# A change to a kernel

A Trainium2 kernel in raw Bass. Each change is traced through the code before it is run; then its result is given, and at the end why.

## The inputs

From the reference program:

~~~python
kernel_name = 'mk_metaformer_d2_conv_nhwc768_r4_fcccb0'
~~~

The reference program's inputs, by name, type and shape:

~~~text
x: float32 [8, 16, 16, 192]
L0_conv_qkv_w: float32 [576, 192]
L0_conv_qkv_b: float32 [576]
L0_conv_proj_w: float32 [192, 192]
L0_conv_proj_b: float32 [192]
L0_conv_rel_pos_h: float32 [27, 16]
L0_conv_rel_pos_w: float32 [27, 16]
L0_ffn_Wg: float32 [192, 8]
L0_ffn_bg: float32 [8]
L0_ffn_W1: float32 [8, 192, 768]
L0_ffn_b1: float32 [8, 768]
L0_ffn_W2: float32 [8, 768, 192]
L0_ffn_b2: float32 [8, 192]
L1_conv_qkv_w: float32 [144, 48]
L1_conv_proj_w: float32 [192, 192]
L1_conv_proj_b: float32 [192]
L1_ffn_gate_w: float32 [8, 192]
L1_ffn_w1: float32 [8, 192, 768]
L1_ffn_b1: float32 [8, 768]
L1_ffn_w2: float32 [8, 768, 192]
L1_ffn_b2: float32 [8, 192]
~~~

## The kernel

This version passes the check below. Parts that the changes do not touch are left out, as marked.

~~~python
from contextlib import ExitStack
import concourse.bass as bass
from concourse import mybir
F32 = mybir.dt.float32
F32R = mybir.dt.float32r
BF16 = mybir.dt.bfloat16
F16 = mybir.dt.float16
I32 = mybir.dt.int32
ALU = mybir.AluOpType
ACT = mybir.ActivationFunctionType
AX = mybir.AxisListType
P = 128
IMGS, SIDE, C = 8, 16, 192
PIX = SIDE * SIDE
T = IMGS * PIX
TILES = T // P
KC = 96
# ... lines 18 to 21 left out
WS, NH, HD = 14, 12, 16
WA = WS * WS
WAH = WA // 2
NBD = SIDE * (SIDE - WS)
NBC = (SIDE - WS) * WS
# ... lines 27 to 42 left out
DIL = (1, 2, 3)
GRP, GCH = 4, C // 4
SPU = 8
E, F, FT = 8, 768, 768 // P
SLOTS = 42
# ... lines 48 to 51 left out
def build(nc, a, out):
    ctx = ExitStack()
    with ctx:
# ... lines 55 to 64 left out
        qkvd = dram("qkvd", [HD, 3 * len(DIL) * SPU, GRP, PIX])
        y1d = dram("y1d", [GRP * len(DIL) * SPU, PIX, HD])
        x_sb = sb("x_sb", [P, TILES, C])
# ... lines 68 to 87 left out
        qq = sb("qq", [P, 6144], F32R)
        kk = sb("kk", [P, 6144], F32R)
        pk = sb("pk", [P, NH, PADS], F32R)
        nm = sb("nm", [HC, 2, BT], F32R)
        gw = sb("gw", [P, 2, TILES])
        gidx = sb("gidx", [P, SLOTS], I32)
        sidx = sb("sidx", [P, SLOTS], I32)
        gcur = sb("gcur", [P, 3], I32)
        scur = sb("scur", [P, 3], I32)
        te = sb("te", [1, SLOTS], I32)
        rt = sb("rt", [P, 2816])
        totb = sb("totb", [P, 2, P], BF16)
        hotb = sb("hotb", [P, 2 * TILES * E], BF16)
        hotb_v = hotb[:, :].rearrange("p (c e) -> p c e", e=E)
        ROUTE_STEPS = [0]
        ps = ctx.enter_context(nc.psum_tensor("ps", [P, 8, 512], F32))
# ... lines 104 to 110 stand in the diff
        trib, iotb, onesb, iotsb = (CST[n].bitcast(BF16) for n in ("tri", "iot", "ones", "slots"))
        maskb = CST["mask"].bitcast(BF16).rearrange("p (h n) -> p h n", h=2)
        def ar(word, shape, parts=P):
            n = 1
            for s in shape:
                n *= s
            v = arena[0:parts, word:word + n]
            names = "abcd"[:len(shape)]
            if len(shape) > 1:
                v = v.rearrange(f"p ({' '.join(names)}) -> p {' '.join(names)}",
                                **{k: s for k, s in zip(names, shape)})
            return v
# ... lines 123 to 132 left out
        src_hi = ar(0, [3, BT]).bitcast(F32R)
        src_lo = ar(3 * BT, [3, BT]).bitcast(F32R)
        rel_hi = ar(6 * BT, [3, BT]).bitcast(F32R)
        rel_lo = ar(9 * BT, [3, BT]).bitcast(F32R)
        src_w = ar(12 * BT, [3, BT])
        rel_w = ar(15 * BT, [3, BT])
        pa = [ar(9216 + 1144 * i, [2, 2 * WA]) for i in range(EXPS)]
        pb = [ar(9216 + 1144 * i + 784, [3, NB]) for i in range(EXPS)]
        v0 = [ar(16080 + 1020 * i, [5, NH, VW]) for i in range(2)]
        relt = [ar(18120 + 1568 * i, [WS, H0 * WS]) for i in range(2)]
        ck, cq, cpt = ar(9216, [BT]), ar(9728, [BT]), ar(10240, [PADS])
        kq, kx = ar(10480, [NH]), ar(10492, [NH])
# ... lines 145 to 154 left out
        w1a = ar(0, [E, F])
        w1b = ar(E * F, [E, F // 2])
        w2s = ar(E * W1C, [E, FT, C])
        xn2 = w2s[:, E - 2:E].rearrange("p e f c -> p (e f c)")[:, 0:2 * TPB * C]\
            .rearrange("p (u t c) -> p u t c", u=2, t=TPB)
        raw = [ar(E * W1C + (E - 1) * W2C + W2C - (2 - u) * P, [P]) for u in range(2)]
# ... lines 161 to 163 left out
        hidT = [ar(E * F * 3 // 2 + F * r, [FT, P]) for r in range(3)]
# ... lines 165 to 168 left out
        yt = ar(0, [TILES, 2, C])
        q0 = qq[:, :].rearrange("p (c h n) -> p c h n", c=CPB, h=HC)
        k0 = kk[:, :].rearrange("p (c h n) -> p c h n", c=CPB, h=HC)
        S = {}
        def s_(name):
            if name not in S:
                S[name] = sem(name)
            return S[name]
        def blocks_of(v):
            return v.rearrange("p (b i y x) -> p b i y x", b=BLKS, i=2, y=SIDE)
# ... lines 179 to 187 left out
        def ln_moments(v, n, bs):
# ... lines 189 to 201 left out
            nc.vector.tensor_scalar(veps[:, bs[0]:bs[-1] + 1], mv[:, bs[0]:bs[-1] + 1, :, 1], LN_EPS[n], None, ALU.add)\
                .then_inc(s_("ln_eps"), 1)
        def ln_power(pool, n, bs):
            pool.wait_ge(s_("ln_eps"), turn_of(n, bs))
            nc.gpsimd.tensor_tensor(rstd[:, bs[0]:bs[-1] + 1], veps[:, bs[0]:bs[-1] + 1],
                                    CST["power"].unsqueeze(2).broadcast_to([P, len(bs), TPB]), ALU.pow)\
                .then_inc(s_("ln_root"), 1)
        def ln_refine(v, n, bs):
# ... lines 210 to 212 left out
            nc.vector.scalar_tensor_tensor(w, r, -0.5, r, ALU.mult, ALU.mult).then_inc(s_("ln_step"), 1)
            v.wait_ge(s_("ln_step"), turn * 2 - 1)
            nc.vector.tensor_tensor(w, w, e, ALU.mult).then_inc(s_("ln_step"), 1)
            v.wait_ge(s_("ln_step"), turn * 2)
            nc.vector.scalar_tensor_tensor(r, w, 1.5, r, ALU.add, ALU.mult).then_inc(s_("ln_rstd"), 1)
            v.wait_ge(s_("ln_rstd"), turn)
        def normalise_tile(to, b, j):
            return nc.vector.tensor_scalar(to, x_sb[:, b * TPB + j, :], mv[:, b, j, 0:1], rstd[:, b, j:j + 1],
                                           ALU.subtract, ALU.mult)
# ... lines 222 to 227 left out
        def block_scales(v, n, b):
            ln_refine(v, n, range(b, b + 1))
            nc.vector.scalar_tensor_tensor(offset[:, b], mv[:, b, :, 0], -1.0, rstd[:, b], ALU.mult, ALU.mult)\
# ... lines 231 to 239 left out
        def ln_transpose(pe, b):
# ... lines 241 to 243 left out
            for k in range(2):
                for j in range(TPB):
                    last = nc.tensor.transpose(ps[0:KC, b % 2 * 2 + k, j * P:(j + 1) * P],
                                               xn[:, b % 2, j, k * KC:(k + 1) * KC], ident)
# ... lines 248 to 257 left out
        def nx_transpose(pe, l, b):
# ... lines 259 to 268 left out
            for k in range(2):
                for j in range(TPB):
                    last = nc.tensor.transpose(ps[0:KC, nx_bank(l, b) + k, j * P:(j + 1) * P],
                                               x_sb[:, b * TPB + j, k * KC:(k + 1) * KC], ident)
            last.then_inc(s_("nx_transposed"), 1)
        def nx_copy(act, l, b):
# ... lines 275 to 277 left out
            elif l == 0:
                act.wait_ge(s_("misc_full"), FULL["v1", BLKS - 1])
            u = nx_bank(l, b)
            nc.scalar.activation(xnTb[b % 2][:, :, :], ps[0:KC, u:u + 2, :], ACT.Copy).then_inc(s_("nx_copied"), 1)
        def raw_logits(pe, l, b):
            pe.wait_ge(s_("nx_copied"), l * BLKS + b + 1)
            for k in range(2):
                for j in range(TPB):
                    last = nc.tensor.matmul(ps[32 * j:32 * j + E, nx_bank(l, b), 0:P], wg[l][:, k, :],
                                            xnTb[b % 2][:, k, j * P:(j + 1) * P], start=k == 0, stop=k == 1,
                                            skip_group_check=True)
# ... lines 289 to 295 left out
        def router_logits(pe, l, b):
            pe.wait_ge(s_("raw_copied"), l * BLKS + b + 1)
            nc.tensor.transpose(ps[:, LOGITS, b * P:b * P + RAW_ROWS], raw[b % 2][0:RAW_ROWS],
                                ident[0:RAW_ROWS, 0:RAW_ROWS]).then_inc(s_("logits_mm"), 1)
        def window_pieces(s):
            rest = s[:, 2 * WA:BT].rearrange("p (i n) -> p i n", i=2)
            return (s[:, 0:2 * WA].rearrange("p (i y x) -> p i y x", i=2, x=WS),
                    rest[:, :, 0:NBD].rearrange("p i (y x) -> p i y x", x=SIDE - WS),
                    rest[:, :, NBD:NB1].rearrange("p i (y x) -> p i y x", x=WS))
        def natural_pieces(s):
            v = s.rearrange("p (i y x) -> p i y x", i=2, y=SIDE)
            return v[:, :, 0:WS, 0:WS], v[:, :, :, WS:SIDE], v[:, :, WS:SIDE, 0:WS]
# ... lines 308 to 314 left out
        FRONT = ("x0", "x1", "t0", "t2", "r0", "r1", "t1", "r2", "v0", "v1")
        EARLY = ("x0", "x1", "t0", "t2", "r0", "r1", "t1")
        def misc_uses():
            for n, kind in enumerate(FRONT):
                yield kind, 0, n, n
            for n, kind in enumerate(EARLY):
                yield kind, 1, 10 + 2 * n, 10 + 2 * n + (kind == "r0")
            yield "m", 0, 18.5, 18.5
            for b in range(BLKS):
# ... lines 324 to 327 left out
                if b + 1 < BLKS:
                    yield "r2", b + 1, at(0, 2), at(2, 0)
                    yield "v0", b + 1, at(6, 0), at(6, 0)
                    yield "v1", b + 1, at(9, 0), at(9, 0)
                if b + 2 < BLKS:
                    yield "x0", b + 2, at(3, 0), at(3, 0)
# ... lines 334 to 369 left out
        def stores(kind):
            lo, hi = slice(0, H0), slice(H0, NH)
            q_hi, q_lo = slice(0, HD), slice(QLO, QLO + HD)
            k_hi, k_lo = slice(0, HD), slice(HD, 2 * HD)
            rh, rw = slice(QREL, QREL + WS), slice(QREL + WS, QREL + 2 * WS)
            lh, lw = slice(QRELLO, QRELLO + WS), slice(QRELLO + WS, QRELLO + 2 * WS)
# ... lines 376 to 388 left out
        def store(eng, kind, b):
            for to, rows, heads, src, m, p0, p1 in stores(kind):
                eng.dma_start(to[b, rows, heads].rearrange("r h n -> h r n"), src[p0:p1, m].bitcast(F32))\
# ... lines 392 to 396 left out
        def attn0_sync(sp):
            def load(b, cc):
# ... lines 399 to 406 left out
                hs = slice(cc * HC, (cc + 1) * HC)
# ... lines 408 to 492 left out
        def attn0_vector(v):
# ... lines 494 to 507 left out
            def centre_router_weights(bank):
                for l in range(2):
                    sums = ps[0:KC, bank, 5 * KC + l * E:5 * KC + (l + 1) * E].unsqueeze(1).broadcast_to([KC, 2, E])
                    nc.vector.scalar_tensor_tensor(wg[l][:], sums, -1.0 / C, wg[l][:], ALU.mult, ALU.add)\
                        .then_inc(s_("wg_centred"), 1)
            def values(b, g):
# ... lines 514 to 521 left out
                nc.vector.tensor_tensor(v0[b % 2][0:NB, 4, hs, 0:HD],
                                        ps[0:NB, bank, 4 * KC:5 * KC].rearrange("p (h c) -> p h c", c=HD),
                                        bias[0:NB], ALU.add).then_inc(s_("dve_emptied"), 1)
# ... lines 525 to 591 left out
        def attn0_tensor(pe):
            mm = nc.tensor.matmul
# ... lines 594 to 684 left out
            def values_product(n, part):
                b, g = n // (NH // HP), n % (NH // HP)
                pe.wait_ge(s_("os_ready"), n)
                pe.wait_ge(s_(EMPTIED["v1", b][0]), EMPTIED["v1", b][1])
# ... lines 689 to 766 left out
            pe.wait_ge(s_(EMPTIED["v1", 0][0]), EMPTIED["v1", 0][1])
# ... lines 768 to 994 left out
        COLS = 2 * TILES
# ... lines 996 to 1014 left out
        def moe_sync(sp, l):
            if l == 0:
                sp.wait_ge(s_("pv_done"), GROUPS)
            else:
                sp.wait_ge(s_("y1_out"), 16 * 4 * len(DIL))
# ... lines 1020 to 1038 left out
        def moe_vector(v, l):
# ... lines 1040 to 1052 left out
            logits, masked, shifted, place, ex = (tmp(TILES, E) for _ in range(5))
# ... lines 1054 to 1058 left out
            pos, row, tile_, place_, slab = (tmp(COLS) for _ in range(5))
# ... lines 1060 to 1071 left out
            rev = CST["rev"].unsqueeze(1).broadcast_to([P, TILES, E])
# ... lines 1073 to 1076 left out
            step(vec.tensor_tensor(logits, ps[:, LOGITS, :].rearrange("p (t n) -> p t n", t=TILES)[:, :, 0:E],
                                   per_token(rstd[:, :, :].rearrange("p b j -> p (b j)")), ALU.mult))
            step(vec.tensor_tensor(logits, logits, bg[l][:].unsqueeze(1).broadcast_to([P, TILES, E]), ALU.add))
            for k, (src, value) in enumerate(((logits, top), (masked, second))):
                step(vec.tensor_reduce(value, src, AX.X, ALU.max))
                step(vec.tensor_tensor(place, src, per_token(value), ALU.is_equal))
                step(vec.tensor_tensor(place, place, rev, ALU.mult))
                step(vec.tensor_reduce(best, place, AX.X, ALU.max))
                step(vec.tensor_tensor(hot[:, k], place, per_token(best), ALU.is_equal))
                if k == 0:
                    vec.tensor_tensor(shifted, logits, per_token(top), ALU.subtract).then_inc(s_("shifted"), 1)
                    step(vec.scalar_tensor_tensor(masked, hot[:, 0], -1e30, logits, ALU.mult, ALU.add))
# ... lines 1089 to 1092 left out
            step(vec.tensor_scalar(counts.bitcast(I32), ps[:, RANKS, COLS * E:COLS * E + E], float(P - 1), None, ALU.add))
            step(vec.tensor_scalar(counts.bitcast(I32), counts.bitcast(I32), 7, None, ALU.logical_shift_right))
            step(vec.tensor_copy(tiles, counts.bitcast(I32)))
            step(vec.tensor_tensor(below, CST["lt"].rearrange("p (a b) -> p a b", a=E),
                                   tiles.unsqueeze(1).broadcast_to([P, E, E]), ALU.mult))
            step(vec.tensor_reduce(first_tile, below, AX.X, ALU.add))
            vec.tensor_tensor(end, first_tile, tiles, ALU.add)
            step(vec.tensor_scalar(base, first_tile, float(P), None, ALU.mult))
            step(vec.tensor_tensor(slot, ps[:, RANKS, 0:COLS * E].rearrange("p (c e) -> p c e", e=E), per_column(base),
                                   ALU.add))
            step(vec.tensor_tensor(slot, slot, hot_flat, ALU.mult))
            step(vec.tensor_reduce(pos, slot, AX.X, ALU.add))
            step(vec.tensor_copy(row.bitcast(I32), pos))
            vec.tensor_scalar(tile_.bitcast(I32), row.bitcast(I32), 7, None, ALU.logical_shift_right)
            step(vec.tensor_scalar(pos.bitcast(I32), row.bitcast(I32), P - 1, None, ALU.bitwise_and))
            place16 = place_.bitcast(F16)[:, 0:COLS].rearrange("p (q c) -> p q c", c=PIECE)
            slab16 = slab.bitcast(F16)[:, 0:COLS].rearrange("p (q c) -> p q c", c=PIECE)
            vec.tensor_copy(place16.rearrange("p q c -> p (q c)"), pos.bitcast(I32))
# ... lines 1111 to 1115 left out
            vec.tensor_tensor(ids, slots16.unsqueeze(1).broadcast_to([P, PIECES1, SLOTS, PIECE]),
                              slab16.unsqueeze(2).broadcast_to([P, PIECES1, SLOTS, PIECE]), ALU.is_equal)\
# ... lines 1118 to 1120 left out
            vec.tensor_tensor(ids, ids, tok16.unsqueeze(2).broadcast_to([P, PIECES1, SLOTS, PIECE]), ALU.mult)\
# ... lines 1122 to 1124 left out
            step(vec.tensor_tensor(over, CST["iots"][0:1].unsqueeze(2).broadcast_to([1, SLOTS, E - 1]),
                                   end[0:1, 0:E - 1].unsqueeze(1).broadcast_to([1, SLOTS, E - 1]), ALU.is_ge))
            v.wait_ge(s_("tables_mm"), l + 1)
            step(vec.tensor_copy(low, ps[:, TABLES, SLOTS:2 * SLOTS]))
            step(vec.tensor_tensor(table, ps[:, TABLES, 0:SLOTS], low, ALU.add))
            vec.tensor_scalar(gidx[:], table, -1.0, 0.0, ALU.add, ALU.max).then_inc(s_("routed"), 1)
            step(vec.tensor_reduce(owner, over, AX.X, ALU.add))
            vec.tensor_copy(te[:], owner).then_inc(s_("te_ready"), 1)
            step(vec.tensor_scalar(low, low, 0.0, None, ALU.is_gt))
            vec.tensor_scalar(empty, table, 0.0, 4.0 * T, ALU.is_equal, ALU.mult)
            step(vec.scalar_tensor_tensor(twice, table, 2.0, low, ALU.mult, ALU.add))
            step(vec.scalar_tensor_tensor(sidx[:], twice, -2.0, empty, ALU.add, ALU.add))
            v.wait_ge(s_("exp_gates"), l + 1)
            step(vec.tensor_reduce(total, ex, AX.X, ALU.add))
            step(vec.reciprocal(gw[:, 0], total))
            step(vec.tensor_tensor(place, ex, hot[:, 1], ALU.mult))
            step(vec.tensor_reduce(share, place, AX.X, ALU.add))
            step(vec.tensor_tensor(gw[:, 1], share, gw[:, 0], ALU.mult))
            if l == 1:
                step(vec.tensor_tensor(total, gw[:, 0], gw[:, 1], ALU.add))
                step(vec.tensor_scalar(total, total, 1e-9, None, ALU.add))
                step(vec.reciprocal(total, total))
                step(vec.tensor_tensor(gw[:], gw[:], total.unsqueeze(1).broadcast_to([P, 2, TILES]), ALU.mult))
# ... lines 1148 to 1152 left out
            def result(n, trip, r):
# ... lines 1154 to 1156 left out
                vec.tensor_tensor(ys[r], product(r), b2s[:, e, :], ALU.add).then_inc(s_("y_ready"), 1)
# ... lines 1158 to 1188 left out
            for b in range(BLKS):
                v.wait_ge(s_(f"y_in{b}"), 16 * (l + 1))
                for k in range(2):
                    if k:
                        v.wait_ge(s_("first_added"), l * BLKS + b + 1)
                    for t in range(b * TPB, (b + 1) * TPB):
                        last = vec.scalar_tensor_tensor(x_sb[:, t], yt[:, t, k], gw[:, k, t:t + 1], x_sb[:, t],
                                                        ALU.mult, ALU.add)
# ... lines 1197 to 1204 left out
        def moe_tensor(pe, l):
            n0 = l * MT
            mm = nc.tensor.matmul
# ... lines 1208 to 1211 left out
            for _ in range(4):
                mm(ps[:, 2, :], ident, cst[:, 0:BT], start=True, stop=True)
            pe.wait_ge(s_("hot_ready"), l + 1)
            flat = hotb_v.rearrange("p c e -> p (c e)")
            for h in range(2):
                last = mm(ps[:, TOTALS, h:h + 1], flat[:, h * P:(h + 1) * P], onesb[:, 0:1], start=True, stop=True)
            last.then_inc(s_("totals_mm"), 1)
            mm(ps[:, RANKS, 0:COLS * E], trib, flat, start=True, stop=False, skip_group_check=True)
            pe.wait_ge(s_("totals_out"), l + 1)
            for h in range(2):
                last = mm(ps[:, RANKS, 0:COLS * E + E], totb[:, h], maskb[:, h], start=False, stop=h == 1,
                          skip_group_check=True)
            last.then_inc(s_("ranks_mm"), 1)
            for _ in range(6):
                mm(ps[:, 0, :], ident, cst[:, 0:BT], start=True, stop=True)
            for c in range(COLS):
                if c % PIECE == 0:
                    pe.wait_ge(s_("hots_ready"), (l * COLS + c) // PIECE + 1)
                k = c // TILES
                last = mm(ps[:, TABLES, k * SLOTS:(k + 1) * SLOTS], rowhot[:, c // PIECE, :, c % PIECE],
                          ids[:, c // PIECE, :, c % PIECE],
                          start=c % TILES == 0, stop=c % TILES == TILES - 1)
            last.then_inc(s_("tables_mm"), 1)
            for _ in range(4):
                mm(ps[:, 0, :], ident, cst[:, 0:BT], start=True, stop=True)
            def gathered(n, trip, r):
                pe.wait_ge(s_(f"gathered{r}"), (trip + 1 + l * TRIPS) * 16)
                nc.tensor.transpose(arrived(r)[:, 0], xg[r][:, 0:KA], ident)
                nc.tensor.transpose(arrived(r)[:, 1], xg[r][:, KA:2 * P], ident)\
                    .then_inc(s_("trx_done"), 1)
            def upper(n, r, first):
# ... lines 1243 to 1246 left out
                for f in range(FT):
                    last = mm(hidden(r, f), wcura[r][:, f * P:(f + 1) * P], xgT[r][:, 0, :], start=f < 2, stop=False,
                              skip_group_check=True)
                last.then_inc(s_("upper_done"), 1)
            def lower(n, r):
                pe.wait_ge(s_("wcurb_ready"), n + 1)
                for f in range(FT):
                    rows = slice(f % 2 * KB, (f % 2 + 1) * KB)
                    last = mm(hidden(r, f), wcurb[r][rows, f // 2 * P:(f // 2 + 1) * P], xgT[r][rows, 1, :], start=False,
                              stop=f >= FT - 2, skip_group_check=True)
                last.then_inc(s_("up_done"), 1)
            def down(n, r):
                e = pe.value_load(te[0:1, bass.ds(n - n0, 1)], min_val=0, max_val=E - 1)
                pe.wait_ge(s_("hid_ready"), n + 1)
                for f in range(FT):
                    last = mm(product(r), hidT[r][:, f, :], w2s[:, e, f, :], start=f == 0, stop=f == FT - 1)
# ... lines 1263 to 1279 left out
        def moe_scalar(act, l):
# ... lines 1281 to 1284 left out
            act.wait_ge(s_("shifted"), l + 1)
            nc.scalar.activation(rt[:, 4 * TILES * E:5 * TILES * E], rt[:, 2 * TILES * E:3 * TILES * E], ACT.Exp)\
# ... lines 1287 to 1305 left out
        def moe_pool(pool, l):
            def held(kind, before):
                pool.wait_ge(s_(f"held{kind}"), before)
                nc.gpsimd.tensor_tensor(credit[0:1, 12 + kind:13 + kind], credit[0:1, 0:1], credit[0:1, 0:1], ALU.add)\
# ... lines 1310 to 1327 left out
            for b in range(BLKS):
# ... lines 1329 to 1335 left out
                for cols, src in ((slice(0, C), slice(0, C)), (slice(C, 2 * P), slice(KA, C))):
                    pool.dma_start(rows[:, :, cols], normed(1, b)[:, :, src]).then_inc(s_(f"xn_kept{b % 2}"), 16)
# ... lines 1338 to 1355 left out
        QR = SIDE // 4
        QPIX = QR * SIDE
        QKV_UNITS = 12
        NEIGH = [(dy, dx) for dx in (0, -1, 1) for dy in (-1, 0, 1)]
        NN = len(NEIGH)
        LAST_FIRST = range(len(DIL) - 1, -1, -1)
        TERMS = 6
        def position(i):
            return len(DIL) - 1 - i
        def halo(d):
# ... lines 1366 to 1387 stand in the diff
        mx1 = rt[:, 3 * NN * QPIX:3 * NN * QPIX + QPIX]
        sm1 = [rt[:, 3 * NN * QPIX + (1 + i) * QPIX:3 * NN * QPIX + (2 + i) * QPIX] for i in range(3)]
        yT = [rt[0:KC + 1, u * 2 * BT:(u + 1) * 2 * BT].rearrange("p (k n) -> p k n", k=2) for u in range(2)]
        SCORES, SUMS = ((6, 7), (0, 1), (4, 5)), (2, 6, 0)
        def unit_of(t):
# ... lines 1393 to 1396 left out
        STORES = QKV_UNITS // len(DIL)
        def store_qkv(eng, phase):
            for k in range(STORES):
                unit, n = STORES * phase + k, ((2 - phase) * STORES + k) * UNIT
                eng.wait_ge(s_("qkv_staged"), 2 * unit + 2)
                eng.dma_start(qkvd[:, n:n + UNIT].rearrange("c n g x -> c n (g x)"), stage[:, unit])\
                    .then_inc(s_(f"qkv_out{phase}"), 16)
# ... lines 1404 to 1412 stand in the diff
                to = dst[i][quarter * 32:(quarter + 1) * 32, :, row:row + hi - lo, :]
                eng.dma_start(to.rearrange("p c y x -> p c (y x)"), src[:, :, lo * SIDE:hi * SIDE])\
# ... lines 1415 to 1432 stand in the diff
            for i, t in ((1, 0), (1, 1), (2, 2)):
                load_qkv(sp, i, t)
            sp.wait_ge(s_("qkv_out2"), 16 * STORES)
            for i, t in ((0, 0), (0, 1), (1, 2), (0, 2)):
                load_qkv(sp, i, t)
            for i in LAST_FIRST:
                sp.wait_ge(s_("acc_ready"), position(i) + 1)
                for quarter in range(4):
                    dst = y1d.rearrange("(g i b) (q n) c -> i q b g (n c)", i=3, b=SPU, q=4)[i, quarter]
                    sp.dma_start(dst, acc[i][quarter * 32:(quarter + 1) * 32]).then_inc(s_("y1_out"), 16)
            sp.wait_ge(s_("y1_out"), 16 * 12)
            flat = y1d.rearrange("s n c -> (s n c)").rearrange("(t p c) -> p t c", p=P, c=C)
            for b in range(BLKS):
                sp.dma_start(yl[:, b * TPB:(b + 1) * TPB], flat[:, b * TPB:(b + 1) * TPB])\
                    .then_inc(s_(f"yl_in{b}"), 16)
# ... lines 1448 to 1454 stand in the diff
            store_qkv(pool, 2)
        def attn1_vector(v):
            vec = nc.vector
            def shifted(t, i, n):
                d, (dy, dx) = DIL[i], NEIGH[n]
                x0, w = columns(d, dx)
                return t[i][:, :, d + dy * d:d + dy * d + QR, x0 + dx * d:x0 + dx * d + w]
            def in_columns(t, i, n):
                x0, w = columns(DIL[i], NEIGH[n][1])
                return t.rearrange("p c (y x) -> p c y x", x=SIDE)[:, :, :, x0:x0 + w]
            def products(i, col):
                pos = position(i)
                if col == 0:
                    v.wait_ge(s_(f"q_in{i}"), 4 * 16)
# ... lines 1469 to 1477 stand in the diff
            def scores(i):
                pos = position(i)
                v.wait_ge(s_("sc_copied"), pos + 1)
                vec.tensor_reduce(mx1, sc[i].rearrange("p (n x) -> p x n", n=NN), AX.X, ALU.max).then_inc(s_("soft"), 1)
                v.wait_ge(s_("soft"), pos + 1)
                vec.tensor_tensor(by_neighbour(sc[i]), by_neighbour(sc[i]), mx1.unsqueeze(1).broadcast_to([P, NN, QPIX]),
                                  ALU.subtract).then_inc(s_("sc_ready"), 1)
            def weights(i):
                pos = position(i)
                v.wait_ge(s_("ex_ready"), pos + 1)
                vec.tensor_reduce(sm1[i], sc[i].rearrange("p (n x) -> p x n", n=NN), AX.X, ALU.add).then_inc(s_("norm"), 1)
                v.wait_ge(s_("norm"), 3 * pos + 1)
                vec.reciprocal(sm1[i], sm1[i]).then_inc(s_("norm"), 1)
                v.wait_ge(s_("norm"), 3 * pos + 2)
                vec.tensor_tensor(by_neighbour(sc[i]), by_neighbour(sc[i]), sm1[i].unsqueeze(1).broadcast_to([P, NN, QPIX]),
                                  ALU.mult).then_inc(s_("norm"), 1)
                v.wait_ge(s_("norm"), 3 * pos + 3)
            def value_product(i, n, to):
                x0, w = columns(DIL[i], NEIGH[n][1])
# ... lines 1497 to 1503 stand in the diff
                if m >= TERMS:
                    v.wait_ge(s_("pv_sum"), m - TERMS + 1)
                return term[m % TERMS]
            def values(i):
                v.wait_ge(s_(f"v_in{i}"), 4 * 16)
# ... lines 1509 to 1528 stand in the diff
            scores(2)
            products(0, 0)
            weights(2)
            values(2)
            products(0, 1)
            products(0, 2)
            scores(1)
            weights(1)
            values(1)
# ... lines 1538 to 1543 stand in the diff
                v.wait_ge(s_("proj1_mm"), b + 1)
                xs = x_sb[:, b * TPB:(b + 1) * TPB, :].rearrange("p (h t) c -> p h t c", h=2)
                u = b % 2 * 2
                nc.vector.tensor_tensor(xs, xs, ps[:, u:u + 2, 0:2 * C].rearrange("p h (t c) -> p h t c", t=2), ALU.add)\
                    .then_inc(s_("proj1_out"), 1)
                v.wait_ge(s_("proj1_out"), b + 1)
# ... lines 1550 to 1553 left out
        def attn1_tensor(pe):
            mm = nc.tensor.matmul
            for b in range(BLKS):
                ln_transpose(pe, b)
            for t in range(2 * QKV_UNITS):
                image, u = unit_of(t)
                pair = t % 2
                if t < 2:
                    pe.wait_ge(s_("tp_free"), 2 * pair + 2)
                else:
                    pe.wait_ge(s_("qkv_staged"), t - 1)
                for g in range(2):
                    at = (2 * pair + g) * BT + image * PIX
                    last = mm(ps[0:KC, 4 + pair, g * PIX:(g + 1) * PIX], wqkv1[:, u % 3, :], xnT_v[:, u // 3, at:at + PIX],
                              start=True, stop=True)
                last.then_inc(s_("qkv_mm"), 1)
            def channel_sums(i):
                pos = position(i)
                if pos == 2:
                    pe.wait_ge(s_("qkv_staged"), 2 * QKV_UNITS)
# ... lines 1574 to 1597 stand in the diff
            neighbour_sums(2)
            channel_sums(0)
            neighbour_sums(1)
            neighbour_sums(0)
            def transpose(b):
# ... lines 1603 to 1605 left out
                for k in range(2):
                    for j in range(TPB):
                        last = nc.tensor.transpose(ps[0:KC, 4 + b % 2 * 2 + k, j * P:(j + 1) * P],
                                                   yl[:, b * TPB + j, k * KC:(k + 1) * KC], ident)
# ... lines 1610 to 1623 left out
            for _ in range(12):
                nc.tensor.matmul(ps[:, 4, :], ident, cst[:, 0:BT], start=True, stop=True)
# ... lines 1626 to 1641 left out
        def attn1_scalar(act):
# ... lines 1643 to 1647 left out
            for t in range(2 * QKV_UNITS):
# ... lines 1649 to 1651 left out
            def copy_scores(i):
                pos = position(i)
                for bank, cols, count in ((SCORES[pos][0], slice(0, 6 * QPIX), 2), (SCORES[pos][1], slice(6 * QPIX, NN * QPIX), 3)):
                    act.wait_ge(s_("qk_sum"), 3 * pos + count)
                    last = nc.scalar.activation(sc[i][:, cols], ps[:, bank, 0:cols.stop - cols.start], ACT.Copy)
                last.then_inc(s_("sc_copied"), 1)
            def exponentials(i):
                act.wait_ge(s_("sc_ready"), position(i) + 1)
# ... lines 1660 to 1666 stand in the diff
                    .then_inc(s_("acc_ready"), 1)
            copy_scores(2)
            exponentials(2)
            copy_scores(1)
            value_sums(2)
# ... lines 1672 to 1698 left out
        def _(sp):
# ... lines 1700 to 1708 left out
            for i, name in enumerate(("relh", "relw")):
# ... lines 1710 to 1731 left out
        def _(v):
# ... lines 1733 to 1739 left out
            nc.vector.tensor_scalar(keys, keys, HD ** -0.5, None, ALU.mult).then_inc(s_("wqk_ready"), 1)
            nc.vector.tensor_scalar(bqk0[P // 2:P, 1:2], bqk0[P // 2:P, 1:2], HD ** -0.5, None, ALU.mult)\
                .then_inc(s_("wqk_ready"), 1)
            nc.vector.tensor_scalar(bqk0[:, 2:3], bqk0[:, 2:3], HD ** -0.5, None, ALU.mult).then_inc(s_("wqk_ready"), 1)
            ln_moments(v, 0, rest)
            v.wait_ge(s_("pad_in"), 32)
            nc.vector.tensor_scalar(kq[0:R_MAX + 1], kq[0:R_MAX + 1], HD ** -0.5, None, ALU.mult).then_inc(s_("pad_step"), 1)
# ... lines 1747 to 1752 left out
            nc.vector.tensor_tensor(pk[0:R_MAX + 1], cpt[0:R_MAX + 1].unsqueeze(1).broadcast_to([R_MAX + 1, NH, PADS]),
                                    kx[0:R_MAX + 1].unsqueeze(2).broadcast_to([R_MAX + 1, NH, PADS]), ALU.add)\
# ... lines 1755 to 1776 left out
        def _(pool):
            for k, (name, n) in enumerate((("down_done", 2),)):
# ... lines 1779 to 1785 left out
def window_tokens():
    import numpy as np
    y, x = np.divmod(np.arange(PIX), SIDE)
    order = [(y < WS) & (x < WS), x >= WS, (y >= WS) & (x < WS)]
    own = np.concatenate([np.flatnonzero(m) for m in order])
    block = np.concatenate([own[:WA], PIX + own[:WA], own[WA:], PIX + own[WA:]])
    return np.concatenate([b * BT + block for b in range(BLKS)])
def layout(i):
# ... lines 1794 to 1825 left out
    for l, n in enumerate((("L0_ffn_W1", "L0_ffn_b1", "L0_ffn_W2", "L0_ffn_b2"),
# ... lines 1827 to 1833 left out
    tok, img = tok[:BT] % PIX, tok[:BT] // PIX
    y, x = np.divmod(np.arange(PIX), SIDE)
# ... lines 1836 to 1845 left out
    py, px = np.divmod(np.arange(WA), WS)
# ... lines 1847 to 1850 left out
    edge = SIDE - WS
    for n in range(2):
        for m in range(1, 4):
# ... lines 1854 to 1857 left out
            cp[r, :WA] = ((px < edge) | (m == 2)) & ((py < edge) | (m == 1))
            cp[r, WA:] = 1
    o["cq"], o["ck"], o["cpad"] = cq, ck, cp
    p, e, s = np.arange(P), np.arange(E), np.arange(SLOTS)
    token = np.arange(TILES)[None, :] * P + p[:, None]
    col = np.arange(2 * TILES * E)
    sums = np.zeros((2, P, 2 * TILES * E + E), f)
    for h in range(2):
        sums[h, :, :col.size] = (p[:, None] % E == col % E) & (p[:, None] // E + h * TILES < col // E)
        sums[h, :, col.size:] = p[:, None] % E == e
    def halfwords(v):
        bits = np.ascontiguousarray(v, f).view(np.uint32) >> 16
        return np.ascontiguousarray(bits.astype(np.uint16)).view(f)
    tok16 = np.tile(token + 1, (1, 2))
    half = np.concatenate([np.tile(np.repeat(p, 8), (P, 1)), np.tile(np.repeat(s, 8), (P, 1)), tok16], 1)
    o["hc"] = np.ascontiguousarray(half.astype(np.float16)).view(f)
    o["cst"] = np.concatenate([
# ... lines 1875 to 1881 stand in the diff
    import concourse.bacc as bacc
    from concourse.bass_utils import run_bass_kernel_spmd
    arrays = layout({k: np.asarray(v) for k, v in inputs.items()})
    nc = bacc.Bacc("TRN2", target_bir_lowering=False, num_devices=1)
    aps = {k: nc.dram_tensor(f"in_{k}", v.shape, mybir.dt.from_np(v.dtype), kind="ExternalInput").ap()
# ... lines 1887 to 1892 left out
    return natural.reshape(IMGS, SIDE, SIDE, C)
~~~

## The check

Each version is built for the chip and then run in the instruction-level simulator with its race detector on. The run must end, and the outputs must be finite and agree with the reference within bounds. A version can fail by a data race, a semaphore race, a deadlock, NaN or inf, wrong values, a read of memory that it has not written, or a refusal by the build. The simulator fills memory that was never written with NaN and refuses most reads of bytes that still belong to an earlier tile.

## Change 1, to the kernel above

~~~diff
--- before.py
+++ after.py
@@ -104,7 +104,7 @@
         at = 0
         CST, CST_AT = {}, {}
         for name, n in (("ident", 128), ("rev", E), ("lt", E * E), ("tok", TILES), ("iots", SLOTS), ("ones", 1), ("power", 1),
-                        ("tri", P // 2), ("iot", P // 2), ("mask", 2 * TILES * E + E), ("slots", SLOTS // 2)):
+                        ("tri", P // 2), ("iot", P // 2), ("mask", 2 * TILES * E + E), ("slots", SLOTS // 2), ("fold", 32)):
             CST[name], CST_AT[name] = cst[:, at:at + n], at
             at += n
         ident = CST["ident"]
@@ -1366,22 +1366,23 @@
             return QR + 2 * d
         def columns(d, dx):
             return max(0, -dx * d), SIDE - d * abs(dx)
-        k1, v1, k_edges = [], [], []
+        CHQ = HD // 4
+        k1 = [kk[:, i * CHQ * PIX:(i + 1) * CHQ * PIX].rearrange("p (c y x) -> p c y x", c=CHQ, x=SIDE).bitcast(F32)
+              for i in range(len(DIL))]
+        v1, edges = [], []
         at1 = 0
         for d in DIL:
             n = HD * halo(d) * SIDE
-            for views, home in ((k1, kk), (v1, qq)):
-                rows_ = home[:, at1:at1 + n].rearrange("p (c y x) -> p c y x", c=HD, x=SIDE)
-                views.append(rows_.bitcast(F32))
-                k_edges += [rows_[0:32, :, 0:d, :], rows_[96:P, :, QR + d:QR + 2 * d, :]]
+            rows_ = qq[:, at1:at1 + n].rearrange("p (c y x) -> p c y x", c=HD, x=SIDE)
+            v1.append(rows_.bitcast(F32))
+            edges += [rows_[0:32, :, 0:d, :], rows_[96:P, :, QR + d:QR + 2 * d, :]]
             at1 += n
         q_home = [pk[:, :, :].rearrange("p h n -> p (h n)").bitcast(F32)[:, k * HD * QPIX:(k + 1) * HD * QPIX] for k in range(2)]
         q_home.append(xn[:, :, :, :].rearrange("p u t c -> p (u t c)")[:, 0:HD * QPIX])
-        q1 = [home.rearrange("p (c y x) -> p c y x", c=HD, x=SIDE) for home in q_home]
+        q1 = [home.rearrange("p (c y x) -> p c y x", c=CHQ, x=SIDE) for home in q_home]
         stage = ar(0, [QKV_UNITS, GRP * PIX], KC)
-        prod = ar(QKV_UNITS * GRP * PIX, [NN, HD, QPIX])
+        prod = ar(QKV_UNITS * GRP * PIX, [NN, CHQ, PIX])
         term = [ar(k * HD * QPIX, [HD, QPIX]) for k in range(TERMS)]
-        second_term = ar(TERMS * HD * QPIX, [HD, QPIX])
         acc = [ar((TERMS + 1 + i) * HD * QPIX, [QPIX * HD]) for i in range(3)]
         yl = xt_(0, [TILES, C])
         sc = [rt[:, i * NN * QPIX:(i + 1) * NN * QPIX] for i in range(3)]
@@ -1404,9 +1405,13 @@
         def load_qkv(eng, i, t):
             d = DIL[i]
             dst = (q1, k1, v1)[t]
-            src = qkvd[:, (i * 3 + t) * SPU:(i * 3 + t + 1) * SPU].rearrange("c b g x -> (b g) c x")
-            edge = d if t else 0
-            for quarter in range(4):
+            units = slice((i * 3 + t) * SPU, (i * 3 + t + 1) * SPU)
+            src = qkvd[:, units].rearrange("c b g x -> (b g) c x")
+            for quarter in range(4 if t < 2 else 0):
+                eng.dma_start(dst[i][quarter * 32:(quarter + 1) * 32].rearrange("p c y x -> p c (y x)"),
+                              src[:, quarter * CHQ:(quarter + 1) * CHQ]).then_inc(s_(f"{'qkv'[t]}_in{i}"), 16)
+            edge = d
+            for quarter in range(4 if t == 2 else 0):
                 lo = max(0, quarter * QR - edge)
                 hi = min(SIDE, (quarter + 1) * QR + edge)
                 row = lo - (quarter * QR - edge)
@@ -1415,18 +1420,22 @@
                     .then_inc(s_(f"{'qkv'[t]}_in{i}"), 16)
         def clear_edges(act):
             zero = CST["lt"][:, 0:1]
-            for edge in k_edges:
+            for edge in edges:
                 parts = edge.shape[0]
                 nc.scalar.activation(edge, zero[0:parts].unsqueeze(2).unsqueeze(3).broadcast_to(list(edge.shape)), ACT.Copy)\
                     .then_inc(s_("edges_clear"), 1)
         def clear_columns(v):
             rows_ = prod.rearrange("p n c (y x) -> p n (c y) x", x=SIDE)
             d = max(DIL)
+            nc.vector.memset(prod[:, 0:NN:3, :, 0:d * SIDE], 0.0)
+            nc.vector.memset(prod[:, 2:NN:3, :, (SIDE - d) * SIDE:PIX], 0.0).then_inc(s_("rows_clear"), 1)
+            v.wait_ge(s_("rows_clear"), 1)
             nc.vector.memset(rows_[:, 3:6, :, 0:d], 0.0)
-            nc.vector.memset(rows_[:, 6:9, :, SIDE - d:SIDE], 0.0)
+            nc.vector.memset(rows_[:, 6:9, :, SIDE - d:SIDE], 0.0).then_inc(s_("columns_clear"), 1)
+            v.wait_ge(s_("columns_clear"), 1)
         def attn1_sync(sp):
             store_qkv(sp, 0)
-            sp.wait_ge(s_("edges_clear"), len(k_edges))
+            sp.wait_ge(s_("edges_clear"), len(edges))
             sp.wait_ge(s_("qkv_out0"), 16 * STORES)
             load_qkv(sp, 2, 1)
             sp.wait_ge(s_("qkv_out1"), 16 * STORES)
@@ -1448,7 +1457,7 @@
         def attn1_pool(pool):
             for b in range(BLKS):
                 ln_power(pool, 2, range(b, b + 1))
-            pool.wait_ge(s_("edges_clear"), len(k_edges))
+            pool.wait_ge(s_("edges_clear"), len(edges))
             pool.wait_ge(s_("qkv_out0"), 16 * STORES)
             load_qkv(pool, 2, 0)
             store_qkv(pool, 1)
@@ -1469,9 +1478,13 @@
                     v.wait_ge(s_(f"k_in{i}"), 4 * 16)
                 if pos:
                     v.wait_ge(s_("qk_sum"), 3 * (pos - 1) + col + 1)
-                x0, w = columns(DIL[i], NEIGH[3 * col][1])
+                d = DIL[i]
                 for n in range(3 * col, 3 * col + 3):
-                    last = vec.tensor_tensor(in_columns(prod[:, n], i, n), q1[i][:, :, :, x0:x0 + w], shifted(k1, i, n), ALU.mult)
+                    dy, dx = NEIGH[n]
+                    (y0, h), (x0, w) = columns(d, dy), columns(d, dx)
+                    last = vec.tensor_tensor(prod[:, n].rearrange("p c (y x) -> p c y x", x=SIDE)[:, :, y0:y0 + h, x0:x0 + w],
+                                             q1[i][:, :, y0:y0 + h, x0:x0 + w],
+                                             k1[i][:, :, y0 + dy * d:y0 + dy * d + h, x0 + dx * d:x0 + dx * d + w], ALU.mult)
                 last.then_inc(s_("qk_prod"), 1)
             def by_neighbour(s):
                 return s.rearrange("p (n x) -> p n x", n=NN)
@@ -1497,7 +1510,7 @@
                 weight = sc[i][:, n * QPIX:(n + 1) * QPIX].rearrange("p (y x) -> p y x", x=SIDE)[:, :, x0:x0 + w]
                 return vec.tensor_tensor(in_columns(to, i, n), shifted(v1, i, n),
                                          weight.unsqueeze(1).broadcast_to([P, HD, QR, w]), ALU.mult)
-            made, pairs = [0], [0]
+            made = [0]
             def next_term():
                 m = made[0]
                 made[0] += 1
@@ -1509,20 +1522,8 @@
                 if position(i) == 0:
                     for phase in range(3):
                         v.wait_ge(s_(f"qkv_out{phase}"), 16 * STORES)
-                    for n in range(NN):
-                        value_product(i, n, next_term()).then_inc(s_("pv_term"), 1)
-                    return
-                for col in range(3):
-                    value_product(i, 3 * col + 2, next_term()).then_inc(s_("pv_term"), 1)
-                    a_ = next_term()
-                    if pairs[0]:
-                        v.wait_ge(s_("pv_term"), made[0] - 2)
-                    value_product(i, 3 * col, a_)
-                    value_product(i, 3 * col + 1, second_term).then_inc(s_("pair"), 1)
-                    pairs[0] += 1
-                    v.wait_ge(s_("pair"), pairs[0])
-                    vec.tensor_tensor(in_columns(a_, i, 3 * col), in_columns(a_, i, 3 * col), in_columns(second_term, i, 3 * col),
-                                      ALU.add).then_inc(s_("pv_term"), 1)
+                for n in range(NN):
+                    value_product(i, n, next_term()).then_inc(s_("pv_term"), 1)
             for i in (2, 1):
                 for col in range(3):
                     products(i, col)
@@ -1538,6 +1539,7 @@
             scores(0)
             weights(0)
             values(0)
+            v.wait_ge(s_("pv_term"), NN * len(DIL))
             for u in range(2):
                 vec.memset(rt[KC:KC + 1, u * 2 * BT:u * 2 * BT + BT], 1.0).then_inc(s_("y_ones"), 1)
             for b in range(BLKS):
@@ -1574,24 +1576,25 @@
                 for col in range(3):
                     pe.wait_ge(s_("qk_prod"), 3 * pos + col + 1)
                     to = ps[:, SCORES[pos][col // 2], col % 2 * 3 * QPIX:(col % 2 + 1) * 3 * QPIX]
-                    for c in range(HD):
-                        last = mm(to.rearrange("p (n x) -> p n x", n=3), ident, prod[:, 3 * col:3 * col + 3, c, :],
-                                  start=c == 0, stop=c == HD - 1)
+                    for c in range(CHQ):
+                        for q in range(4):
+                            last = mm(to[q * 32:(q + 1) * 32].rearrange("p (n x) -> p n x", n=3), CST["fold"],
+                                      prod[:, 3 * col:3 * col + 3, c, q * QPIX:(q + 1) * QPIX],
+                                      start=c == 0, stop=c == CHQ - 1, skip_group_check=True)
                     last.then_inc(s_("qk_sum"), 1)
             made = [0]
             def neighbour_sums(i):
                 pos = position(i)
-                terms = [n // 3 for n in range(NN)] if pos == 0 else [n // 2 for n in range(6)]
-                for k, col in enumerate(terms):
+                for n in range(NN):
                     m = made[0]
                     made[0] += 1
                     pe.wait_ge(s_("pv_term"), m + 1)
-                    x0, w = columns(DIL[i], NEIGH[3 * col][1])
+                    x0, w = columns(DIL[i], NEIGH[n][1])
                     for half in range(2):
                         cs = slice(half * HD // 2, (half + 1) * HD // 2)
                         src = term[m % TERMS][:, cs].rearrange("p c (y x) -> p (c y) x", x=SIDE)[:, :, x0:x0 + w]
                         dst = ps[:, SUMS[pos] + half, :].rearrange("p (r x) -> p r x", x=SIDE)[:, :, x0:x0 + w]
-                        last = mm(dst, ident, src, start=k == 0, stop=k == len(terms) - 1, skip_group_check=True)
+                        last = mm(dst, ident, src, start=n == 0, stop=n == NN - 1, skip_group_check=True)
                     last.then_inc(s_("pv_sum"), 1)
             channel_sums(2)
             channel_sums(1)
@@ -1660,7 +1663,7 @@
                 nc.scalar.activation(sc[i], sc[i], ACT.Exp, scale=HD ** -0.5).then_inc(s_("ex_ready"), 1)
             def value_sums(i):
                 pos = position(i)
-                act.wait_ge(s_("pv_sum"), (9, 15, 21)[pos])
+                act.wait_ge(s_("pv_sum"), NN * (pos + 1))
                 u = SUMS[pos]
                 nc.scalar.activation(acc[i].rearrange("p (x c) -> p c x", c=HD),
                                      ps[:, u:u + 2, :].rearrange("p u (c x) -> p (u c) x", x=QPIX), ACT.Copy)\
@@ -1875,7 +1878,8 @@
         np.eye(P, dtype=f), np.tile((E - e).astype(f), (P, 1)), np.tile((e[None, :] < e[:, None]).astype(f).reshape(-1), (P, 1)),
         (token + 1).astype(f), np.tile(s.astype(f), (P, 1)), halfwords(np.ones((P, 2))),
         np.full((P, 1), -0.5, f), halfwords(p[:, None] < p[None, :]),
-        halfwords(np.tile(p, (P, 1))), halfwords(np.concatenate(list(sums), 1)), halfwords(np.tile(s, (P, 1)))], 1)
+        halfwords(np.tile(p, (P, 1))), halfwords(np.concatenate(list(sums), 1)), halfwords(np.tile(s, (P, 1))),
+        np.tile(np.eye(32, dtype=f), (P // 32, 1))], 1)
     return {k: np.ascontiguousarray(o[k]) for k in INPUTS}
 def kernel(**inputs):
     import numpy as np
~~~

### Trace

1. Hunks in order.
- Constants: `("fold", 32)` is appended to the `CST` list.
- Views: `k1` becomes [P, 4, 16, 16] in `kk`. `v1` alone stays in `qq` with `edges`. `q1` becomes [P, 4, 16, 16], `prod` becomes [9, 4, 256], and `second_term` is gone.
- `load_qkv`: q and k are split by channel quarter, v by image row quarter.
- `clear_columns`: two row memsets, with semaphores `rows_clear` and `columns_clear`.
- Sync and pool: they wait for `len(edges)`.
- `products`: whole-image shifts in both directions.
- `values`: nine terms for each dilation; `pair` is gone.
- One wait is added, `pv_term` at 27, before the `rt` memsets.
- `channel_sums`: four 32-row matmuls with `fold`. `neighbour_sums`: nine terms always. `value_sums`: waits for 9, 18, 27.
- Host: `np.tile(np.eye(32), (4, 1))` is appended to `cst`.

2. Constant layout. The name widths are 128, 8, 64, 16, 42, 1, 1, 64, 64, 264, 21 and 32, so `fold` starts at 673 and the width is 705. The host concatenation is eye, rev, lt, token, slots, ones, -0.5, tri, iot, mask, slots halfwords, fold, which is the same order. The eye is [32, 32] tiled four times down, giving [128, 32]. The `cst` allocation and its load are left out. Whether the width follows the input cannot be read here.

3. Sizes. `CHQ` = 4, so each `k1` takes 1024 words and three take 3072 of 6144 in `kk`. `v1` takes 16·16·(6+8+10) = 6144 words, exactly `qq`. `q1` is 4·16·16 = 1024, equal to the old 16·4·16. `prod` is 9·4·256 = 9216, equal to 9·16·64, at words 12288 to 21504. Terms lie in 0 to 6144 and `acc` in 7168 to 10240, so neither meets `prod`.

4. Loads. Unit slice `src` is [(b g)=32, 16, 256]. Quarter 0 sends channels 0 to 3 to partitions 0 to 31, and quarter 3 sends channels 12 to 15 to 96 to 127. Both sides are [32, 4, 256]. Four DMAs of 16 give 64, matching `4 * 16` for `q_in` and `k_in`. For t = 2 the first loop runs zero times and the second four, so `v_in` also gets 64. The v rows use the old formulas.

5. Does `kk` lose an ordering when its edge clears go? Its k loads still follow `sp.wait_ge(s_("edges_clear"), len(edges))`, now 6, and `qkv_out0`. `edges` has 2·3 = 6 entries and one increment comes from each. The layer-0 attention that used `kk` lies before the layer-0 MoE, whose results fed the layer-1 q, k and v. The k loads need those stores, so the order is carried by data.

6. Does any `prod` element go unwritten? `NEIGH` runs dx 0, -1, 1 outside and dy -1, 0, 1 inside. Thus n = 0, 3, 6 have dy = -1, and `columns(3, -1)` = (3, 13): rows 0 to 2 are skipped, which `prod[:, 0:NN:3, :, 0:48]` clears. n = 2, 5, 8 have dy = 1 and (0, 13): rows 13 to 15 are skipped, and words 208 to 256 are cleared. Columns 0 to 2 of n 3..5 and 13 to 15 of n 6..8 are cleared too. The next dilations, 2 and 1, write wider, and the remaining border is still zero. Out-of-image scores are zero, as they were with zeroed k halos.

7. Corner memsets overlap the row memsets, for example n = 3, rows 0 to 2, columns 0 to 2. `v.wait_ge(s_("rows_clear"), 1)` orders them. The increment sits on the second memset, and the Trainium skill page on PSUM states that the VectorE queue is strict FIFO, so the first is covered. `columns_clear` orders the later products. The call site is left out. New clears over words 12288 to 15360 could meet older arena readers only if it stood before the MoE ends, which the lines do not show.

8. Products, n = 3, d = 3: output rows 3:16, columns 3:16; k rows 0:13, columns 0:13. n = 8: output 0:13, k 3:16. All in range, with three free dimensions at most on each operand, as `shifted` had. Reuse of column group `col` waits for `qk_sum` at 3(pos-1)+col+1: 1 for the first reuse, 6 for the last column of pos 2. The PE increments nine times.

9. `channel_sums`. `fold` is K = 128, M = 32: row m sums partitions m, 32+m, 64+m, 96+m, the four channel quarters of one unit. Four c values complete the 16 channels. Moving data is [128, 3, 64] at pixels 64q; output is partitions 32q to 32q+31, [32, 3, 64]. That restores the old score layout of row quarter by unit. Output starts 0, 32, 64, 96 are legal column tiles.

10. Do four interleaved groups in one bank clear each other's bits? At c = 0 each q starts once, each in its own 32-partition quadrant. The Trainium skill page on PSUM says `first_mm` clears bank × written quadrants, so they are independent. Column group 1 starts after group 0 is complete in that bank, and only bits are cleared. Scalar copies wait for `qk_sum` 3pos+2 before reading the first bank. By then both column groups are finished, and the third goes to the other bank.

11. Value terms. m runs 0 to 26. m = 6 waits `pv_sum` 1, m = 14 waits 9, m = 26 waits 21: always the reader of term m-6. The PE consumes in the same order, with `pv_term` m+1. n = 0 has dx = 0, so the starting matmul writes all 16 columns of both banks; narrower columns accumulate later and read only columns just written. Banks are 2,3, then 6,7, then 0,1; the old score data there was copied before the `weights` that feed those terms.

12. Deadlock? DVE: products 2 and 1, scores 2, product (0,0), weights 2, values 2. The PE reaches `neighbour_sums(2)` after `channel_sums(1)`, which needs only finished products. `products(0,1)` and `(0,2)` precede `values(1)`, so `channel_sums(0)` passes before `neighbour_sums(1)`. ACT waits for 9, then 18, then 27, the ends of each group.

13. Removed waits were on `pair` and on `pv_term` for the in-place add, and the add is gone with them. The last products read `sc` inside `rt`, and the memsets on partition 96 write words 0 to 512 and 1024 to 1536 there. `v.wait_ge(s_("pv_term"), NN * len(DIL))` = 27 closes this; exactly 27 increments are issued.

14. Weighing. The riskiest access is the PE read of `prod` border elements that no product writes; the row and column memsets with `columns_clear` close it. What remains are unseen places: the width and loading of `cst`, and where `clear_columns` is called. No printed line shows a fault, so the forecast is a pass.

Verdict before the run: it passes the check (chance of passing: 84 in 100).

### Result

The version passed the check. It also gave the right result on a Trainium2 chip.

## Why change 1 passed

A near version failed with a data race:

~~~text
RaceCondition: Single-core race (core 0)
WRITE(rt) without proper synchronization with prior op READ(rt) which is DVE instruction #687, but this WRITE is only synchronized with DVE instructions through #686.
Prior Instruction I-1885 : DVE TensorTensor wait:S[pv_sum]>=16 out=[dt.float32@arena_set+3073:[[21504, 128], [16, 64], [1, 15]]] in=[dt.float32@qq_set:[[6144, 128], [96, 16], [16, 4], [1, 15]], dt.float32@rt_set+193:[[2816, 128], [0, 16], [16, 4], [1, 15]]] op=AluOpType.mult  update:S[pv_term]++1
Current Instruction I-1896 : DVE Memset out=[dt.float32@rt_set+270336:[[2816, 1], [1, 512]]] mode=Const constant=1065353216  update:S[y_ones]++1
~~~

From that version to this one:

~~~diff
--- before.py
+++ after.py
@@ -1540,4 +1540,5 @@
             weights(0)
             values(0)
+            v.wait_ge(s_("pv_term"), NN * len(DIL))
             for u in range(2):
                 vec.memset(rt[KC:KC + 1, u * 2 * BT:u * 2 * BT + BT], 1.0).then_inc(s_("y_ones"), 1)
~~~

The riskiest place is the end of `attn1_vector`. The `value_product` calls of `values(0)` read `sc[0]` in `rt`, and the `y_ones` memsets then overwrite `rt` on partition 96. Before the change, the last wait on `pair` came after the last product, and so covered those reads. The change removes it. `v.wait_ge(s_("pv_term"), NN * len(DIL))` replaces it: 3·9 = 27 terms.

The near version lacks only that line. Its message names the pair. The write offset 270336 is 96·2816, words 0 to 511, which is the u = 0 memset. The read at `rt_set+193` is n = 3 of dilation 1 (3·64 + 1). It writes `term[3]` (3·1024 + 1) and waits `pv_sum` for 16, so m = 21.

The last product, m = 26, waits `pv_sum` for 21, which implies only that m = 20 finished. That fits "only synchronized with DVE instructions through #686". Terms 21 to 26 stay unordered.

The rule comes from the message: DVE program order alone does not order a write after a read. The Trainium skill's VectorE page likewise says the DRAIN is no data-visibility fence, though it measured read-after-write. The near version on a chip: not run.

The trace in hindsight. The forecast was right. Step 13 decided it: it names the `sc` reads inside `rt`, the two memset ranges and the count 27. It does not say that the removed `pair` wait had protected the same reads.

Step 7 is false in "new clears over words 12288 to 15360": the row clears touch n = 0, 3, 6 and 2, 5, 8, so they reach from 12288 up to 21504.

The other counts hold when recomputed: 673 and 705, six edges, `qk_sum` 1 and 6, `pv_sum` 1, 9 and 21, and 9, 18, 27.

Steps 2 and 7 left the `cst` width and the `clear_columns` call site open, and step 5 inferred the `kk` order from data flow across lines left out. The pass settles these for the simulator; the chip run gave right values.

To carry over. When an in-place combine and its semaphore wait are removed, check which later overwrite on the same engine that wait also ordered after earlier reads, and count whether the remaining waits reach the last reader.
